# A change to a kernel

A Trainium2 kernel in raw Bass. Each change is traced through the code before it is run; then its result is given, and at the end why.

## The inputs

The reference program's inputs, by name, type and shape:

~~~text
L0_attn_x: float32 [1, 4096, 256]
L0_attn_ln_w: float32 [256]
L0_attn_ln_b: float32 [256]
L0_attn_W_in: float32 [256, 768]
L0_attn_conv_w: float32 [384, 3]
L0_attn_A: float32 [16, 16]
L0_attn_Bm: float32 [16, 384]
L0_attn_Cm: float32 [384, 16]
L0_attn_W_out: float32 [384, 256]
L0_ffn_sim_matrix: float32 [256, 16]
L0_ffn_gates: float32 [16]
L0_ffn_q_proj: float32 [16, 256, 128]
L0_ffn_k_proj: float32 [16, 256, 128]
L0_ffn_v_proj: float32 [16, 256, 128]
L0_ffn_o_proj: float32 [16, 128, 256]
L0_c: float32 [1, 256]
L0_wmod: float32 [256, 1536]
~~~

## The kernel

This version passes the check below. Parts that the changes do not touch are left out, as marked.

~~~python
from contextlib import ExitStack
import concourse.bass as bass
from concourse import mybir
F32 = mybir.dt.float32
F32R = mybir.dt.float32r
ALU = mybir.AluOpType
ACT = mybir.ActivationFunctionType
AX_X = mybir.AxisListType.X
def adaln_block_kernel(nc, x, ln_w, ln_b, w_in, conv_w, a_mat, a_mat_t, bm_t, cm_t, w_out,
                       sim, gates, q_proj, k_proj, v_proj, o_proj, cond, wmod, out):
    P = 128
    N, C = x.shape
    KC = C // P
    INNER = w_in.shape[1] // 2
    FI = INNER // P
    S = a_mat.shape[0]
    TAPS = conv_w.shape[1]
    E, _, H = q_proj.shape
    BT = 512
    TT = BT // P
    NB = N // BT
# ... lines 22 to 28 left out
    SCAN = BT.bit_length() - 1
    X2_COLS = TT * C
# ... lines 31 to 39 left out
    def wait(eng, sem, value):
        if not isinstance(value, int) or value > 0:
            eng.wait_ge(sem, value)
    class Link:
        def __init__(self, eng, sem, per):
            self.eng, self.sem, self.per, self.n, self.base = eng, sem, per, 0, 0
        def block(self, i, p):
            assert self.n in (0, self.per), (self.sem, self.n)
            self.n, self.base = 0, upto(i, p, self.per)
        def done(self, ins):
            ins.then_inc(self.sem, 1)
            self.n += 1
        def wait(self):
            self.eng.wait_ge(self.sem, self.base + self.n)
# ... lines 54 to 64 left out
    with ExitStack() as whole:
# ... lines 66 to 69 left out
        def sem(name):
            return whole.enter_context(nc.semaphore(name))
        sb = alloc(whole)
        ident = sb("ident", [P, P])
        ones_f = sb("ones_f", [P, P])
        ones_r = sb("ones_r", [1, P], F32R)
        modv = sb("modv", [P, 6, C])
# ... lines 77 to 79 left out
        ps = whole.enter_context(nc.psum_tensor("ps", [P, 8, 512], F32))
        memory = sb("memory", [P, 11 * C * TT + 768])
        taken = [0]
        def carve(shape, at=None):
            n = 1
            for d in shape:
                n *= d
            start = taken[0] if at is None else at
            taken[0] = max(taken[0], start + n)
            assert taken[0] <= memory.shape[1]
            flat = memory[:, start:start + n]
            if len(shape) == 1:
                return flat
            if len(shape) == 2:
                return flat.rearrange("p (a b) -> p a b", b=shape[1])
            return flat.rearrange("p (a b c) -> p a b c", b=shape[1], c=shape[2])
# ... lines 96 to 101 left out
        sg = carve([FI, BT])
        n2 = carve([TT, C], at=2 * X2_COLS)
        ht = carve([KC, BT], at=3 * X2_COLS)
        h2 = carve([TT, C])
        x2 = carve([TT, C])
        gy = carve([FI, BT])
        h2t = carve([KC, BT])
        wmod_at = taken[0]
        data = carve([FI, BT + TAPS - 1])
        cv = carve([FI, BT])
        wmod_ld = carve([KC, 6 * C], at=wmod_at)
        win = carve([KC, 2 * INNER], at=5 * X2_COLS)
# ... lines 114 to 120 stand in the diff
        win_hi = memory_r[:, 0:WIN_COLS].rearrange("p (k n) -> p k n", k=KC)
        win_lo = memory_r[:, WIN_COLS:2 * WIN_COLS].rearrange("p (k n) -> p k n", k=KC)
        xt_parts = memory_r[:, 2 * WIN_COLS:].rearrange("p (q l k n) -> p q l k n", q=2, l=2, k=KC)
        xt_hi = [xt_parts[:, q, 0] for q in range(2)]
        xt_lo = [xt_parts[:, q, 1] for q in range(2)]
# ... lines 126 to 131 left out
        w_hi = sb("w_hi", [P, KC, E, 3, H], F32R)
        w_lo = sb("w_lo", [P, KC, E, 3, H], F32R)
        wst = sb("wst", [P, 2, KC, 3, H])
        pad = 4 * S
        powers = sb("powers", [P, SCAN, pad + P])
# ... lines 137 to 140 left out
        sim_sq = sb("sim_sq", [P, KC, E])
        sig_gates = sb("sig_gates", [P, E])
        col_inv = sb("col_inv", [P, E])
        half_e = sb("half_e", [P, E])
        wout = sb("wout", [P, FI, C])
        cm_parts = sb("cm_parts", [3 * S, INNER], F32R)
        rank = sb("rank", [P, TT, E])
        c_col = sb("c_col", [P, KC])
        c_sig = sb("c_sig", [P, KC])
# ... lines 150 to 159 left out
        scan_s = [sb("scan_a", [P, GT]), sb("scan_b", [P, GT])]
        carry = sb("carry", [P, 1])
# ... lines 162 to 167 stand in the diff
        w_cur = sb("w_cur", [P, 2, TT, E])
        lg = sb("lg", [P, TT, E])
# ... lines 170 to 179 left out
        g_tmp = w_all[:].rearrange("p n e -> p (n e)").rearrange("p (g c) -> p g c", g=2)
        carriers = sem("carriers")
        params_in = sem("params_in")
# ... lines 183 to 189 stand in the diff
        sig_ready = sem("sig_ready")
        win_hi_ready = sem("win_hi_ready")
        cm_hi_ready = sem("cm_hi_ready")
        pre_dve = sem("pre_dve")
        sn_ready = sem("sn_ready")
# ... lines 195 to 200 stand in the diff
        col_ss = sem("col_ss")
        pow_mm = sem("pow_mm")
        pow_ready = sem("pow_ready")
# ... lines 204 to 209 left out
        ht_ready = sem("ht_ready")
        ht_lo_ready = sem("ht_lo_ready")
# ... lines 212 to 216 left out
        csig_ready = sem("csig_ready")
        u_ready = sem("u_ready")
        r_ready = sem("r_ready")
        bu_mm = sem("bu_mm")
        bu_ready = sem("bu_ready")
# ... lines 222 to 263 left out
        win_free = sem("win_free")
        STEPS = TT * E
# ... lines 266 to 280 stand in the diff
        def apart(eng):
            eng.sem_inc(carriers, 1)
        def pw_m(k, shift=0):
            return powers[:, k, pad - S * shift:pad - S * shift + P]
        with nc.Block() as block:
# ... lines 286 to 296 stand in the diff
                    (simt, sim.rearrange("(k p) e -> p k e", p=P)),
                    (sig_gates[:], gates.rearrange("(a e) -> a e", a=1).to_broadcast([P, E])),
# ... lines 299 to 302 left out
                assert len(params) == N_PARAMS
                for dst, src in params:
                    sp.dma_start(dst, src).then_inc(params_in, 16)
                sp.wait_ge(zeroed, 1)
                for g in range(NB):
# ... lines 308 to 319 stand in the diff
                    sp.dma_start(scan_s[0][:], bu_dram[bass.ds(i * 2 + p, 1)].rearrange("a p t -> p (a t)")
                                 ).then_inc(scan_in, 16)
                def states_round(i, p):
# ... lines 323 to 328 left out
                    for n, l in enumerate((0, 1, 0)):
                        sp.dma_start(st_parts[n * S:(n + 1) * S, :].bitcast(F32).rearrange("s (g t) -> s g t", g=NB),
                                     st_dram[l, bass.ds(i * 2 + p, 1)].rearrange("a (g s) t -> s (a g) t", s=S)
                                     ).then_inc(st_in, 16)
                def x2_store(i, p):
                    sp.wait_ge(x2_ready, upto(i, p, 1, 1))
                    sp.dma_start(tok_view(x2_dram)[:, tiles(i, p, 0, TT), :], x2).then_inc(x2_out, 16)
# ... lines 336 to 356 stand in the diff
                    if ahead >= 1:
                        states_round(*following(i, p))
                        x2_store(*following(i, p))
                    if ahead >= 2:
                        scan_load(i + 1, p)
                    if ahead == 0:
                        for g in range(NB):
                            if g == 0:
# ... lines 365 to 369 left out
                                sp.wait_ge(u_ready, NB)
# ... lines 371 to 386 left out
            def _(pool):
                nc.gpsimd.memset(powers_t, 0.0)
                nc.gpsimd.memset(powers[:], 0.0).then_inc(zeroed, 1)
# ... lines 390 to 392 left out
                nc.gpsimd.memset(ones_f[:], 1.0).then_inc(pool_const, 1)
                pool.wait_ge(pool_const, 1)
                nc.gpsimd.affine_select(out=ident[:], in_=ones_f[:], compare_op=ALU.is_equal, fill=0.0, base=0,
                                        pattern=[[1, P]], channel_multiplier=-1).then_inc(pool_const, 1)
                for e in range(E):
                    ins = nc.gpsimd.memset(rank[:, :, e], float(E - e))
                ins.then_inc(pool_const, 1)
                pool.wait_ge(col_ss, 1)
                nc.gpsimd.tensor_tensor(col_inv[:], col_inv[:], half_e[:], ALU.pow).then_inc(col_inv_ready, 1)
# ... lines 402 to 411 left out
                def low_hidden(i, p):
                    pool.wait_ge(ht_ready, upto(i, p, 1, 1))
                    nc.gpsimd.tensor_tensor(xt_lo[1 - p], ht, xt_hi[1 - p].bitcast(F32), ALU.subtract
                                            ).then_inc(ht_lo_ready, 1)
# ... lines 416 to 421 left out
                def residual(i, p):
                    pool.wait_ge(n2_ready, upto(i, p, 1, 1))
                    ga = modv[:, 2:3, :].to_broadcast([P, TT, C])
                    nc.gpsimd.tensor_tensor(hb, hb, ga, ALU.mult).then_inc(h_scaled, 1)
# ... lines 426 to 428 left out
                    nc.gpsimd.tensor_tensor(x2, xt, hb, ALU.add).then_inc(r_ready, 1)
                def conv_out(i, p):
                    pool.wait_ge(csig_ready, upto(i, p, 1, 1))
                    nc.gpsimd.tensor_tensor(sg, sg, cv, ALU.mult).then_inc(u_ready, 1)
                def row_norms(i, p):
# ... lines 434 to 436 left out
                    link_b.done(nc.gpsimd.tensor_scalar(sumsq[:], sumsq[:], 1e-24, None, ALU.max))
                    link_b.wait()
                    nc.gpsimd.tensor_tensor(inv_norm[:], sumsq[:], minus_half[:], ALU.pow
                                            ).then_inc(inv_norm_ready, 1)
                    pool.wait_ge(h2t_ready, upto(i, p, 1, 1))
# ... lines 442 to 451 stand in the diff
                        low_hidden(*a)
                    second_norm(*c)
                    row_norms(*c)
                    if ahead >= 2:
                        conv_out(*a)
                        residual(*a)
                pieces(2, (0, 0), (0, 1))
                def slot(i, p, ahead):
                    if ahead:
                        pieces(ahead, following(i, p), (i + 1, p))
# ... lines 462 to 478 stand in the diff
                    for k in range(KC):
                        nc.scalar.activation(ht[:, k], ps[:, X1 + k, :], ACT.Identity,
                                             bias=lnb[:, k:k + 1], scale=lnw[:, k:k + 1])
                        ins = nc.scalar.activation(xt_hi[1 - p][:, k], ps[:, X1 + k, :], ACT.Identity,
                                                   bias=lnb[:, k:k + 1], scale=lnw[:, k:k + 1])
                    ins.then_inc(ht_ready, 1)
                def project_out(i, p, first=False):
                    wait(act, conv_ready, upto(i, p, 1, 0))
                    wait(act, u_ready, upto(i, p, 1, 0))
                    if first:
                        act.wait_ge(mod_mm, 1)
                        nc.scalar.mul(data[:, :, 0:TAPS - 1], ident[:, 0:FI * (TAPS - 1)].rearrange(
                            "p (f j) -> p f j", f=FI), 0.0)
                    else:
                        nc.scalar.copy(data[:, :, 0:TAPS - 1], data[:, :, BT:BT + TAPS - 1]).then_inc(halo_ready, 1)
                        act.wait_ge(halo_ready, upto(i, p, 1, 0))
                    for f in range(2 * FI):
                        act.wait_ge(proj_mm, upto(i, p, 2 * FI, f + 1))
                        src = ps[:, X0 + (f + 2) % 3, :]
                        if f < FI:
                            nc.scalar.copy(data[:, f, TAPS - 1:], src)
                            nc.scalar.mul(cv[:, f], src, cw[:, f, TAPS - 1:TAPS]).then_inc(proj_evac, 1)
                        else:
                            if f == FI:
                                wait(act, out_mm, upto(i, p, 1, 0))
                            nc.scalar.activation(gy[:, f - FI], src, ACT.Sigmoid).then_inc(proj_evac, 1)
                def conv_sigmoid(i, p):
                    act.wait_ge(conv_ready, upto(i, p, 1, 1))
                    wait(act, bu_mm, upto(i, p, 1, 0))
                    act.wait_ge(ht_lo_ready, upto(i, p, 1, 1))
                    nc.scalar.activation(sg, cv, ACT.Sigmoid).then_inc(csig_ready, 1)
                def bu_store(i, p):
                    act.wait_ge(bu_mm, upto(i, p, 1, 1))
                    wait(act, bu_out, upto(i, p, 16, 0))
                    nc.scalar.copy(bu[:], ps[0:S, X1, :]).then_inc(bu_ready, 1)
                    act.wait_ge(bu_ready, upto(i, p, 1, 1))
# ... lines 515 to 524 left out
                def x_parts(i, p):
# ... lines 526 to 530 left out
                    if not (isinstance(i, int) and 2 * i + p == NB - 1):
                        act.wait_ge(proj_mm, upto(i, p, 2 * FI, 4 * FI))
                    nc.scalar.copy(xt_hi[p], src).then_inc(h2t_ready, 1)
                def exp(i, p):
                    act.wait_ge(shifted_ready, upto(i, p, 1, 1))
                    nc.scalar.activation(shifted[:], shifted[:], ACT.Exp).then_inc(exp_ready, 1)
                def evacuate(i, p, t):
                    act.wait_ge(qk_mm, upto(i, p, TT, t + 1))
                    wait(act, qk_out[t % 2], upto(i, p, 16 * TT // 2, 16 * (t // 2)))
                    nc.scalar.copy(qk_st[:, t % 2], ps[:, QK_BANK, 0:2 * P].rearrange("p (a n) -> p a n", a=2)
                                   ).then_inc(qk_ready, 1)
                    act.wait_ge(qk_ready, upto(i, p, TT, t + 1))
# ... lines 543 to 555 stand in the diff
                    tile(0)
                    if ahead >= 2:
                        project_out(*a)
                    tile(1)
                    row_squares(*c)
# ... lines 561 to 571 stand in the diff
                    else:
                        act.wait_ge(q_in, 16)
                        act.wait_ge(moe_mm, (NB - 1) * STEPS)
                        nc.scalar.copy(q_hi[:, 0], q_st[:, 0]).then_inc(q_hi_ready, 1)
                        for t in range(TT):
                            for g in (2 * t, 2 * t + 1):
                                if g < NB - 1:
                                    act.wait_ge(kv_in[g], 32)
                                    nc.scalar.copy(k_hi[:, g * BT:(g + 1) * BT], k_t[:, g * BT:(g + 1) * BT]
# ... lines 581 to 583 left out
                            act.wait_ge(qk_out[n], 16 * NB * TT // 2)
                            act.wait_ge(v_out[n], 16 * NB * TT // 2)
# ... lines 586 to 642 stand in the diff
                        ins = nc.vector.bn_stats(bst[:, n, t], src[:, t])
                    chain.done(ins)
# ... lines 645 to 663 left out
                def norm_piece(n, i, p):
                    if n == 0:
                        link.block(i, p)
                        dve.wait_ge(x_in, upto(i, p, 16, 16))
                        stats(xt, 0, link).then_inc(mv_ready, 1)
                    elif n == 1:
                        wait(dve, r_ready, upto(i, p, 1, 0))
                        dve.wait_ge(mv_ready, upto(i, p, 2, 1))
                        link.done(modulate(hb, xt, 0, 1))
                    elif n == 2:
                        link.wait()
                        dve.wait_ge(rs_ready, upto(i, p, 2, 1))
                        link.done(shift(hb, 0, 0))
                    elif n == 3:
                        link.wait()
                        stats(hb, 1, link).then_inc(mv_ready, 1)
                    else:
                        wait(dve, bu_mm, upto(i, p, 1, 0))
                        dve.wait_ge(rs_ready, upto(i, p, 2, 2))
                        normalize(n2, hb, 1).then_inc(n2_ready, 1)
                def conv_piece(j, i, p):
                    if j == 0:
                        taps.block(i, p)
                        dve.wait_ge(proj_evac, upto(i, p, 2 * FI, FI))
                    else:
                        taps.wait()
                    for f in range(FI):
                        ins = nc.vector.scalar_tensor_tensor(out=cv[:, f], in0=data[:, f, j:j + BT],
                                                             scalar=cw[:, f, j:j + 1], in1=cv[:, f],
                                                             op0=ALU.mult, op1=ALU.add)
                    if j < TAPS - 2:
                        taps.done(ins)
                    else:
                        ins.then_inc(conv_ready, 1)
# ... lines 698 to 702 left out
                def scan_step(k, i, p):
                    if k == 0 and isinstance(i, int) and i == 0 and p == 0:
                        dve.wait_ge(scan_in, 16)
                    dve.wait_ge(scan_mm, upto(i, p, SCAN, k + 1))
                    tt(scan_s[(k + 1) % 2][:], scan_s[k % 2][:], ps[:, X0, (k % 2) * GT:(k % 2 + 1) * GT], ALU.add
                       ).then_inc(scan_add, 1)
                def state_parts(i, p):
                    dve.wait_ge(scan_add, upto(i, p, SCAN, SCAN))
                    wait(dve, st_out, upto(i, p, 32, 0))
                    nc.vector.tensor_copy(s_parts[:, 0], scan_s[SCAN % 2][:]).then_inc(s_hi_ready, 1)
# ... lines 713 to 715 left out
                def gate_times_y(i, p):
                    dve.wait_ge(y_mm, upto(i, p, 1, 1))
                    dve.wait_ge(proj_evac, upto(i, p, 2 * FI, 2 * FI))
                    tt(gy, gy, ps[:, X0:X0 + FI, :], ALU.mult).then_inc(gy_ready, 1)
# ... lines 720 to 722 left out
                def x2_piece(n, i, p):
                    if n == 0:
# ... lines 725 to 727 left out
                        tt(x2, x2, out_ps, ALU.add).then_inc(x2_ready, 1)
# ... lines 729 to 750 left out
                def route_piece(n, i, p):
# ... lines 752 to 766 left out
                    elif n == 2:
                        link.wait()
                        tt(shifted[:], gated[:], wide(g_max[:]), ALU.subtract).then_inc(shifted_ready, 1)
# ... lines 770 to 815 left out
                NORM_PIECES, X2_PIECES, ROUTE_PIECES = 5, 5, 11
                def piece(n, kind, c, a, ahead):
# ... lines 818 to 825 left out
                    elif kind == "x2":
                        x2_piece(n, *c)
                    elif kind == "route":
                        route_piece(n, *c)
                def max_piece(n):
# ... lines 831 to 868 stand in the diff
                    for s in range(STEPS):
                        t, e = divmod(s, E)
                        dve.wait_ge(moe_mm, upto(i, p, STEPS, s + 1))
                        src, w, dst = ps[:, s % MOE_BANKS, 0:H3], w_cur[:, p, t, e:e + 1], acc[:, t % 2]
                        if e == 0:
                            wait(dve, qk_mm, upto(i, p, TT, t - 1))
                            wait(dve, v_out[t % 2], upto(i, p, 16 * TT // 2, 16 * (t // 2)))
                            ts(dst, src, w, None, ALU.mult).then_inc(moe_acc, 1)
                        else:
                            dve.wait_ge(moe_acc, upto(i, p, STEPS, s))
                            nc.vector.scalar_tensor_tensor(out=dst, in0=src, scalar=w, in1=dst,
                                                           op0=ALU.mult, op1=ALU.add).then_inc(moe_acc, 1)
                        if ahead:
# ... lines 882 to 888 left out
                            if s >= DVE_ROUTE and s - DVE_ROUTE < ROUTE_PIECES:
                                route_piece(s - DVE_ROUTE, *c)
                        elif s >= MAX_FROM and (s - MAX_FROM) % 2 == 1 and (s - MAX_FROM) // 2 < MAX_EARLY:
                            max_piece((s - MAX_FROM) // 2)
# ... lines 893 to 909 stand in the diff
                        for t in range(TT):
                            ins = nc.tensor.transpose(ps[:, X1 + k, t * P:(t + 1) * P],
                                                      n2[:, t, k * P:(k + 1) * P], ident[:])
                    ins.then_inc(n2_transposed, 1)
                def project(f, i, p):
                    if f == 0:
                        pe.wait_ge(ht_lo_ready, upto(i, p, 1, 1))
                        wait(pe, x2_ready, upto(i, p, 1, 0))
                    wait(pe, proj_evac, upto(i, p, 2 * FI, f - 2))
# ... lines 919 to 924 left out
                def input_term(i, p):
                    pe.wait_ge(u_ready, upto(i, p, 1, 1))
                    pe.wait_ge(proj_evac, upto(i, p, 2 * FI, 2 * FI))
# ... lines 928 to 932 left out
                def carry_piece(i, p):
                    pe.wait_ge(w_ready, upto(i, p, 1, 0))
                    pe.wait_ge(s_parts_ready, upto(i, p, 1, 0))
                    nc.tensor.matmul(ps[0:S, X0, P:P + 1], powers[:, 0, pad + P - S:pad + P],
                                     scan_s[SCAN % 2][:, GT - 1:GT], start=True, stop=True).then_inc(carry_mm, 1)
                def scan_piece(k, i, p, first=False):
                    d = 1 << k
                    if k:
                        pe.wait_ge(scan_add, upto(i, p, SCAN, k))
# ... lines 942 to 952 left out
                def y_piece(i, p, ahead):
                    pe.wait_ge(st_in, upto(i, p, 48, 48))
                    pe.wait_ge(bu_ready, upto(i, p, 1, 1))
                    if ahead >= 2:
                        pe.wait_ge(ht_ready, upto(i, p, 1, 2))
# ... lines 958 to 969 left out
                def h2_transposes(i, p):
                    pe.wait_ge(h2_ready, upto(i, p, 1, 1))
                    if not (isinstance(i, int) and 2 * i + p == NB - 1):
                        pe.wait_ge(proj_evac, upto(i, p, 2 * FI, 4 * FI))
# ... lines 974 to 985 left out
                def qk_transposes(i, p, t):
# ... lines 987 to 989 left out
                    nc.tensor.transpose(ps[:, QK_BANK, P:2 * P], acc[:, t % 2, H:2 * H], ident[:]).then_inc(qk_mm, 1)
                def max_piece(n):
# ... lines 992 to 995 left out
                    if n >= 2:
# ... lines 997 to 1019 stand in the diff
                out_piece(0, 0)
                for f in range(2 * FI):
# ... lines 1022 to 1026 left out
                pe.wait_ge(w_lo_ready, E)
                def slot(i, p, ahead):
                    c, a = following(i, p), (i + 1, p)
                    pe.wait_ge(xlo_ready, upto(i, p, 1, 1))
                    for s in range(STEPS):
                        t, e = divmod(s, E)
                        wait(pe, moe_acc, upto(i, p, STEPS, s - MOE_BANKS + 1))
                        rows = slice(t * P, (t + 1) * P)
                        for k in range(KC):
                            for n, (x_part, w_part) in enumerate(((xt_hi, w_hi), (xt_hi, w_lo), (xt_lo, w_hi))):
                                ins = nc.tensor.matmul(
                                    ps[:, s % MOE_BANKS, 0:H3], x_part[p][:, k, rows],
# ... lines 1039 to 1045 stand in the diff
                                carry_piece(*c)
                            if s in SCAN_AT:
                                scan_piece(SCAN_AT[s], *c)
                            if s == PE_Y:
                                y_piece(*c, ahead)
# ... lines 1051 to 1133 left out
        with nc.Block() as block:
# ... lines 1135 to 1153 left out
            def _(pool):
                def finish_tile(i, p, t):
                    pool.wait_ge(y_acc, upto(i, p, TT * E, (t + 1) * E))
                    wait(pool, out_done[t % 2], upto(i, p, 16 * TT // 2, 16 * (t // 2)))
                    nc.gpsimd.tensor_tensor(yo[:, t % 2], y[:, t % 2], modv[:, 5], ALU.mult).then_inc(yo_scaled, 1)
# ... lines 1159 to 1161 left out
                    nc.gpsimd.tensor_tensor(yo[:, t % 2], yo[:, t % 2], x2b[:, t], ALU.add).then_inc(yo_ready, 1)
# ... lines 1163 to 1182 left out
            def _(act):
# ... lines 1184 to 1186 left out
                def split_q(i, p):
                    act.wait_ge(q_in, upto(i, p, 16, 16))
                    nc.scalar.copy(q_hi[:, p], q_st[:, p]).then_inc(q_hi_ready, 1)
                def split_v(g):
                    act.wait_ge(kv_in[g], 32)
                    nc.scalar.copy(v_hi[:, g * TT:(g + 1) * TT], v_all[:, g * TT:(g + 1) * TT]).then_inc(v_hi_ready, 1)
                def max_row(i, p):
                    act.wait_ge(neg_mm, upto(i, p, 1, 1))
                    nc.scalar.copy(neg_row[:, p], ps[0:1, NEG_BANK, :]).then_inc(neg_row_ready, 1)
                def start():
                    last_keys = slice(N - BT, N)
                    act.wait_ge(kv_in[NB - 1], 32)
                    nc.scalar.copy(k_hi[:, last_keys], k_t[:, last_keys]).then_inc(k_hi_ready, 1)
# ... lines 1200 to 1203 left out
                def body(i, p, first, last):
                    more = not last and not (isinstance(i, int) and i == NB // 2 - 1)
                    for j in range(NT):
# ... lines 1207 to 1212 left out
                        if first and O_FROM <= j < O_FROM + E // 2:
                            pair = slice(2 * (j - O_FROM), 2 * (j - O_FROM) + 2)
                            nc.scalar.copy(o_hi[:, pair], o_stage[:, pair]).then_inc(o_hi_ready, 1)
# ... lines 1216 to 1228 left out
                    nc.scalar.copy(ot_hi[:, p], ps[:, O_BANK + p, :]).then_inc(ot_hi_ready, 1)
# ... lines 1230 to 1233 left out
            def _(dve):
# ... lines 1235 to 1272 left out
                def low_part(i, p, j):
                    dve.wait_ge(p_hi_ready, upto(i, p, NT, j + 1))
                    wait(dve, pv_mm, upto(i, p, NT, j - PB + 1))
                    nc.vector.tensor_tensor(p_lo[:, j % PB], pf[:, j % PB], p_hi[:, j % PB].bitcast(F32),
                                            ALU.subtract).then_inc(p_lo_ready, 1)
                def accumulate(i, p, j):
                    t, pair = divmod(j, PAIRS)
                    dve.wait_ge(o_mm, upto(i, p, NT, j + 1))
                    for n in range(2):
                        e = 2 * pair + n
                        src, w = ps[:, Y_BANK + j % 2, n * C:(n + 1) * C], w_out_s[:, p, t, e:e + 1]
                        if e == 0:
                            wait(dve, yo_ready, upto(i, p, TT, t - 1))
                            nc.vector.tensor_scalar(y[:, t % 2], src, w, None, ALU.mult).then_inc(y_acc, 1)
# ... lines 1287 to 1423 left out
~~~

## The check

Each version is built for the chip and then run in the instruction-level simulator with its race detector on. The run must end, and the outputs must be finite and agree with the reference within bounds. A version can fail by a data race, a semaphore race, a deadlock, NaN or inf, wrong values, a read of memory that it has not written, or a refusal by the build. The simulator fills memory that was never written with NaN and refuses most reads of bytes that still belong to an earlier tile.

## Change 1, to the kernel above

~~~diff
--- before.py
+++ after.py
@@ -114,7 +114,8 @@
         cm_ld = carve([INNER], at=4 * X2_COLS)[0:3 * S]
         c_bc = carve([KC, P], at=4 * X2_COLS + INNER)
         simt = carve([KC, E], at=4 * X2_COLS + INNER + KC * P)
-        powers_t = carve([2, P], at=6 * X2_COLS + FI * BT)
+        powers_t = carve([2, P], at=4 * X2_COLS + INNER + KC * P + KC * E)
+        w_third = carve([KC, 3, H], at=6 * X2_COLS + FI * BT)
         assert 2 * N <= taken[0]
         memory_r = sb("memory_r", [P, 4 * INNER * KC + 4 * KC * BT], F32R)
         WIN_COLS, XT_COLS = KC * 2 * INNER, KC * BT
@@ -162,6 +163,7 @@
         s_parts = sb("s_parts", [P, 2, GT], F32R)
         st_parts = sb("st_parts", [3 * S, BT], F32R)
         bu = sb("bu", [S, BT])
+        w_staged = [wst[:, 0], wst[:, 1], w_third]
         w_stage = wst[:].rearrange("p a k t h -> p (a k t h)")
         acc = w_stage[:, 0:2 * H3].rearrange("p (a n) -> p a n", a=2)
         qk_st = w_stage[:, 2 * H3:2 * H3 + 4 * P].rearrange("p (a b n) -> p a b n", a=2, b=2)
@@ -183,7 +185,9 @@
         zeroed = sem("zeroed")
         a_in = sem("a_in")
         x_in = sem("x_in")
-        w_in_sem = [sem("w_in0"), sem("w_in1")]
+        cond_in = sem("cond_in")
+        wmod_in = sem("wmod_in")
+        w_in_sem = [sem(f"w_in{n}") for n in range(3)]
         w_hi_ready = sem("w_hi_ready")
         w_lo_ready = sem("w_lo_ready")
         pool_const = sem("pool_const")
@@ -195,6 +199,7 @@
         wout_ready = sem("wout_ready")
         col_inv_ready = sem("col_inv_ready")
         mod_mm = sem("mod_mm")
+        mod_copied = sem("mod_copied")
         mod_ready = sem("mod_ready")
         parts_ready = sem("parts_ready")
         colnorm_mm = sem("colnorm_mm")
@@ -266,15 +271,16 @@
         MOE_BANKS, QK_BANK = 4, 7
         X0, X1, X2 = 4, 5, 6
         DVE_A, DVE_B, POOL_A, POOL_B = 4, 23, 2, 2
-        DVE_ROUTE = 45
-        N_PARAMS = 13
+        DVE_ROUTE = 46
+        N_PARAMS = 11
+        W_BUFS = len(w_staged)
         MAX_FROM, MAX_EARLY = 6, TT * (KG - 1)
         SCAN_AT = {1 + 2 * k: k for k in range(SCAN)}
-        PE_TRANSPOSE_N2, PE_Y, PE_OUT, PE_PROJECT, PE_TRANSPOSE_H2, PE_LOGITS, PE_BU = 19, 22, 26, 30, 39, 43, 48
+        PE_TRANSPOSE_N2, PE_Y, PE_OUT, PE_PROJECT, PE_TRANSPOSE_H2, PE_LOGITS, PE_BU = 19, 24, 27, 31, 40, 44, 49
         DVE_PIECES = {
             0: ("carry", 0), 2: ("norm", 0), 6: ("norm", 1), 9: ("norm", 2), 12: ("norm", 3), 15: ("norm", 4),
-            23: ("gate", 0), 28: ("x2", 0), 30: ("x2", 1), 32: ("x2", 2), 33: ("x2", 3), 36: ("x2", 4),
-            34: ("conv", 0), 38: ("conv", 1),
+            24: ("gate", 0), 29: ("x2", 0), 31: ("x2", 1), 33: ("x2", 2), 34: ("x2", 3), 37: ("x2", 4),
+            35: ("conv", 0), 39: ("conv", 1),
         }
         def tiles(i, p, t=0, n=1):
             return bass.ds(i * (2 * TT) + p * TT + t, n)
@@ -286,11 +292,11 @@
             @block.sync
             def _(sp):
                 xv = tok_view(x)
+                sp.dma_start(c_col[:], cond).then_inc(cond_in, 16)
                 sp.dma_start(xt, xv[:, 0:TT, :]).then_inc(x_in, 16)
+                sp.dma_start(wmod_ld, wmod.rearrange("(k p) n -> p k n", p=P)).then_inc(wmod_in, 16)
                 cm_rows = [(cm_ld[n * S:(n + 1) * S, :], cm_t) for n in range(3)]
                 params = [
-                    (c_col[:], cond),
-                    (wmod_ld, wmod.rearrange("(k p) n -> p k n", p=P)),
                     (lnw[:], ln_w),
                     (lnb[:], ln_b),
                     (win, w_in.rearrange("(k p) n -> p k n", p=P)),
@@ -308,12 +314,13 @@
                     rows = slice(S * g, S * g + S)
                     sp.dma_start(powers[rows, 0, pad + S * g:pad + S * g + S], a_mat_t).then_inc(a_in, 16)
                     sp.dma_start(powers_t[rows, 0, S * g:S * g + S], a_mat).then_inc(a_in, 16)
-                def load_w(e):
-                    if e >= 2:
-                        sp.wait_ge(w_lo_ready, e - 1)
-                    for t, proj in enumerate((q_proj, k_proj, v_proj)):
-                        sp.dma_start(wst[:, e % 2, :, t], proj[e].rearrange("(k p) h -> p k h", p=P)
-                                     ).then_inc(w_in_sem[e % 2], 16)
+                def load_w(e0, e1):
+                    for e in range(e0, e1):
+                        if e >= W_BUFS:
+                            sp.wait_ge(w_lo_ready, e - W_BUFS + 1)
+                        for t, proj in enumerate((q_proj, k_proj, v_proj)):
+                            sp.dma_start(w_staged[e % W_BUFS][:, :, t], proj[e].rearrange("(k p) h -> p k h", p=P)
+                                         ).then_inc(w_in_sem[e % W_BUFS], 16)
                 def scan_load(i, p):
                     sp.wait_ge(bu_out, upto(i, p, 16, 16))
                     wait(sp, s_parts_ready, upto(i, p, 1, 0))
@@ -336,21 +343,16 @@
                 def x_load(i, p):
                     sp.wait_ge(r_ready, upto(i, p, 1, 0))
                     sp.dma_start(xt, xv[:, tiles(i, p, 0, TT), :]).then_inc(x_in, 16)
-                for e in range(4):
-                    load_w(e)
+                load_w(0, 6)
                 x_load(0, 1)
-                for e in range(4, 6):
-                    load_w(e)
+                load_w(6, 9)
                 scan_load(0, 0)
+                load_w(9, 12)
                 states_round(0, 0)
-                for e in range(6, 9):
-                    load_w(e)
+                load_w(12, 15)
                 x2_store(0, 0)
-                for e in range(9, 12):
-                    load_w(e)
+                load_w(15, E)
                 scan_load(0, 1)
-                for e in range(12, E):
-                    load_w(e)
                 def slot(i, p, ahead):
                     if ahead >= 2:
                         x_load(i + 1, p)
@@ -442,10 +444,9 @@
                     nc.gpsimd.tensor_tensor(xt_lo[p], h2t, xt_hi[p].bitcast(F32), ALU.subtract
                                             ).then_inc(xlo_ready, 1)
                 first_norms(0, 0)
-                low_hidden(0, 0)
                 pool.wait_ge(win_free, 1)
+                pool.wait_ge(mod_ready, 1)
                 residual(0, 0)
-                conv_out(0, 0)
                 def pieces(ahead, c, a):
                     if ahead >= 2:
                         first_norms(*a)
@@ -462,17 +463,22 @@
                 slots(pool, slot)
             @block.scalar
             def _(act):
+                act.wait_ge(cond_in, 16)
+                nc.scalar.activation(c_sig[:], c_col[:], ACT.Sigmoid).then_inc(sig_ready, 1)
+                act.wait_ge(pool_const, 2)
+                nc.scalar.copy(ones_r[:], ones_f[0:1, :])
                 act.wait_ge(params_in, 16 * N_PARAMS)
-                nc.scalar.activation(c_sig[:], c_col[:], ACT.Sigmoid).then_inc(sig_ready, 1)
-                nc.scalar.activation(sig_gates[:], sig_gates[:], ACT.Sigmoid).then_inc(sig_ready, 1)
+                nc.scalar.activation(sig_gates[:], sig_gates[:], ACT.Sigmoid)
                 nc.scalar.copy(win_hi, win).then_inc(win_hi_ready, 1)
                 nc.scalar.copy(cm_parts[:], cm_ld).then_inc(cm_hi_ready, 1)
-                act.wait_ge(pool_const, 1)
-                nc.scalar.copy(ones_r[:], ones_f[0:1, :])
+                act.wait_ge(mod_mm, 1)
+                nc.scalar.copy(modv[:, 3], ps[:, X1, C:2 * C])
+                nc.scalar.copy(modv[:, 2], ps[:, X1, 0:C])
+                nc.scalar.copy(modv[:, 5], ps[:, X2, C:2 * C]).then_inc(mod_copied, 1)
                 def split_w(e0, e1):
                     for e in range(e0, e1):
-                        act.wait_ge(w_in_sem[e % 2], 16 * 3 * (e // 2 + 1))
-                        nc.scalar.copy(w_hi[:, :, e], wst[:, e % 2]).then_inc(w_hi_ready, 1)
+                        act.wait_ge(w_in_sem[e % W_BUFS], 16 * 3 * (e // W_BUFS + 1))
+                        nc.scalar.copy(w_hi[:, :, e], w_staged[e % W_BUFS]).then_inc(w_hi_ready, 1)
                 def hidden(i, p):
                     act.wait_ge(n2_transposed, upto(i, p, 1, 1))
                     wait(act, moe_mm, upto(i, p, STEPS, -2 * STEPS))
@@ -543,13 +549,13 @@
                     cols = bass.ds(i * (2 * BT) + p * BT + t * P, P)
                     act.dma_start(qk_dram[:, :, cols], qk_st[:, t % 2]).then_inc(qk_out[t % 2], 16)
                     act.dma_start(v_dram[cols, :], acc[:, t % 2, 2 * H:]).then_inc(v_out[t % 2], 16)
-                act.wait_ge(pool_const, 2)
-                split_w(0, 1)
+                split_w(0, 3)
                 hidden(0, 0)
                 project_out(0, 0, first=True)
                 conv_sigmoid(0, 0)
-                split_w(1, 4)
+                split_w(3, 6)
                 bu_store(0, 0)
+                split_w(6, 9)
                 def pieces(ahead, c, a, tile):
                     if ahead >= 2:
                         hidden(*a)
@@ -561,11 +567,16 @@
                     x_parts(*c)
                     if ahead >= 2:
                         conv_sigmoid(*a)
+                    exp(*c)
+                    if ahead >= 2:
                         bu_store(*a)
-                    exp(*c)
                     tile(2)
                     tile(3)
-                pieces(2, (0, 0), (0, 1), lambda t: split_w(4 + 3 * t, 7 + 3 * t))
+                def more_weights(t):
+                    split_w(9 + 3 * t, min(12 + 3 * t, E))
+                    if t == 1:
+                        act.wait_ge(w_lo_ready, 15)
+                pieces(2, (0, 0), (0, 1), more_weights)
                 def slot(i, p, ahead):
                     if ahead:
                         pieces(ahead, following(i, p), (i + 1, p), lambda t: evacuate(i, p, t))
@@ -586,57 +597,13 @@
                 slots(act, slot)
             @block.vector
             def _(dve):
-                pre = Link(dve, pre_dve, 0)
-                dve.wait_ge(params_in, 16 * N_PARAMS)
-                dve.wait_ge(sig_ready, 1)
-                pre.done(nc.vector.tensor_tensor(c_sig[:], c_sig[:], c_col[:], ALU.mult))
-                pre.wait()
-                for k in range(KC):
-                    ins = nc.vector.tensor_copy(c_bc[:, k, :], c_sig[:, k:k + 1].to_broadcast([P, P]))
-                pre.done(ins)
-                pre.done(nc.vector.tensor_tensor(sim_sq[:], simt, simt, ALU.mult))
-                dve.wait_ge(a_in, 16 * 2 * NB)
-                dve.wait_ge(pool_const, 2)
-                for blk in (powers[:, 0, pad:], powers_t[:, 0]):
-                    ins = nc.vector.tensor_tensor(blk, blk, ident[:], ALU.add)
-                ins.then_inc(pow_ready, 1)
-                dve.wait_ge(mod_mm, 1)
-                mod_ps = ps[:, X0:X0 + 3, :].rearrange("p b (h n) -> p (b h) n", h=2)
-                nc.vector.tensor_copy(modv[:, 0], mod_ps[:, 0])
-                nc.vector.tensor_scalar(modv[:, 1], mod_ps[:, 1], 1.0, None, ALU.add)
-                nc.vector.tensor_copy(modv[:, 3], mod_ps[:, 3])
-                nc.vector.tensor_scalar(modv[:, 4], mod_ps[:, 4], 1.0, None, ALU.add)
-                for n, g in enumerate((2, 5)):
-                    nc.vector.tensor_copy(modv[:, g], mod_ps[:, g])
-                    ins = nc.vector.tensor_scalar(g_tmp[:, n], mod_ps[:, g], 0.0, 2.0, ALU.is_ge, ALU.mult)
-                pre.done(ins)
-                pre.wait()
-                for n, g in enumerate((2, 5)):
-                    nc.vector.scalar_tensor_tensor(out=modv[:, g], in0=modv[:, g], scalar=-1.0,
-                                                   in1=modv[:, g], op0=ALU.mult, op1=ALU.max)
-                    ins = nc.vector.tensor_scalar(g_tmp[:, n], g_tmp[:, n], -1.0, None, ALU.add)
-                pre.done(ins)
-                pre.wait()
-                for n, g in enumerate((2, 5)):
-                    ins = nc.vector.scalar_tensor_tensor(out=modv[:, g], in0=modv[:, g], scalar=0.25,
-                                                         in1=g_tmp[:, n], op0=ALU.max, op1=ALU.mult)
-                ins.then_inc(mod_ready, 1)
-                dve.wait_ge(colnorm_mm, 1)
-                nc.vector.tensor_scalar(col_inv[:], ps[:, QK_BANK, 0:E], 1e-24, None, ALU.max).then_inc(col_ss, 1)
-                dve.wait_ge(win_hi_ready, 1)
-                nc.vector.tensor_tensor(win_lo, win, win_hi.bitcast(F32), ALU.subtract).then_inc(win_free, 1)
-                dve.wait_ge(cm_hi_ready, 1)
-                third = slice(2 * S, 3 * S)
-                nc.vector.tensor_tensor(cm_parts[third, :], cm_ld[third, :], cm_parts[third, :].bitcast(F32),
-                                        ALU.subtract).then_inc(parts_ready, 1)
-                dve.wait_ge(mod_ready, 1)
                 link, more = Link(dve, dve_a, DVE_A), Link(dve, dve_b, DVE_B)
                 taps = Link(dve, conv_link, TAPS - 2)
                 tt, tr, ts = nc.vector.tensor_tensor, nc.vector.tensor_reduce, nc.vector.tensor_scalar
                 def split_w(e0, e1):
                     for e in range(e0, e1):
                         dve.wait_ge(w_hi_ready, e + 1)
-                        tt(w_lo[:, :, e], wst[:, e % 2], w_hi[:, :, e].bitcast(F32), ALU.subtract
+                        tt(w_lo[:, :, e], w_staged[e % W_BUFS], w_hi[:, :, e].bitcast(F32), ALU.subtract
                            ).then_inc(w_lo_ready, 1)
                 def stats(src, n, chain):
                     for t in range(TT):
@@ -831,38 +798,94 @@
                     g, t = divmod(n, TT)
                     dve.wait_ge(max_mm, n + 1)
                     tr(mx[:, t, g:g + 1], ps[:, X0 + n % 2, :], AX_X, ALU.max).then_inc(max_red, 1)
-                for n in range(NORM_PIECES):
-                    norm_piece(n, 0, 0)
+                def pow_copy(k):
+                    dve.wait_ge(pow_mm, k)
+                    nc.vector.tensor_copy(powers[:, k, pad:], ps[:, QK_BANK, 0:P])
+                    nc.vector.tensor_copy(powers_t[:, k % 2], ps[:, QK_BANK, P:2 * P]).then_inc(pow_ready, 1)
+                pre = Link(dve, pre_dve, 0)
+                norm_piece(0, 0, 0)
+                dve.wait_ge(sig_ready, 1)
+                pre.done(tt(c_sig[:], c_sig[:], c_col[:], ALU.mult))
+                pre.wait()
+                for k in range(KC):
+                    ins = nc.vector.tensor_copy(c_bc[:, k, :], c_sig[:, k:k + 1].to_broadcast([P, P]))
+                pre.done(ins)
+                dve.wait_ge(a_in, 16 * 2 * NB)
+                dve.wait_ge(pool_const, 2)
+                for blk in (powers[:, 0, pad:], powers_t[:, 0]):
+                    ins = tt(blk, blk, ident[:], ALU.add)
+                ins.then_inc(pow_ready, 1)
+                dve.wait_ge(params_in, 16 * N_PARAMS)
+                pre.done(tt(sim_sq[:], simt, simt, ALU.mult))
+                dve.wait_ge(mod_mm, 1)
+                ts(modv[:, 1], ps[:, X0, C:2 * C], 1.0, None, ALU.add)
+                nc.vector.tensor_copy(modv[:, 0], ps[:, X0, 0:C])
+                pre.done(ts(modv[:, 4], ps[:, X2, 0:C], 1.0, None, ALU.add))
+                pre.wait()
+                norm_piece(1, 0, 0)
+                dve.wait_ge(colnorm_mm, 1)
+                ts(col_inv[:], ps[:, QK_BANK, 0:E], 1e-24, None, ALU.max).then_inc(col_ss, 1)
+                norm_piece(2, 0, 0)
+                pow_copy(1)
+                norm_piece(3, 0, 0)
+                pow_copy(2)
+                dve.wait_ge(win_hi_ready, 1)
+                tt(win_lo, win, win_hi.bitcast(F32), ALU.subtract).then_inc(win_free, 1)
+                norm_piece(4, 0, 0)
+                for k in range(3, 6):
+                    pow_copy(k)
+                dve.wait_ge(ht_ready, 1)
+                tt(xt_lo[1], ht, xt_hi[1].bitcast(F32), ALU.subtract).then_inc(ht_lo_ready, 1)
+                dve.wait_ge(mod_copied, 1)
+                for n, g in enumerate((2, 5)):
+                    ins = ts(g_tmp[:, n], modv[:, g], 0.0, 2.0, ALU.is_ge, ALU.mult)
+                pre.done(ins)
+                pre.wait()
+                for n, g in enumerate((2, 5)):
+                    nc.vector.scalar_tensor_tensor(out=modv[:, g], in0=modv[:, g], scalar=-1.0,
+                                                   in1=modv[:, g], op0=ALU.mult, op1=ALU.max)
+                    ins = ts(g_tmp[:, n], g_tmp[:, n], -1.0, None, ALU.add)
+                pre.done(ins)
+                pre.wait()
+                for n, g in enumerate((2, 5)):
+                    ins = nc.vector.scalar_tensor_tensor(out=modv[:, g], in0=modv[:, g], scalar=0.25,
+                                                         in1=g_tmp[:, n], op0=ALU.max, op1=ALU.mult)
+                ins.then_inc(mod_ready, 1)
+                split_w(0, 3)
+                for n in range(TAPS - 1):
+                    conv_piece(n, 0, 0)
+                for k in range(6, SCAN):
+                    pow_copy(k)
+                dve.wait_ge(csig_ready, 1)
+                tt(sg, sg, cv, ALU.mult).then_inc(u_ready, 1)
+                dve.wait_ge(cm_hi_ready, 1)
+                third = slice(2 * S, 3 * S)
+                tt(cm_parts[third, :], cm_ld[third, :], cm_parts[third, :].bitcast(F32), ALU.subtract
+                   ).then_inc(parts_ready, 1)
+                dve.wait_ge(mod_ready, 1)
                 tt(wout[:], wout[:], modv[:, 2:3, :].to_broadcast([P, FI, C]), ALU.mult).then_inc(wout_ready, 1)
                 dve.wait_ge(col_inv_ready, 1)
                 for k in range(KC):
                     ins = tt(sn[:, k], simt[:, k], col_inv[:], ALU.mult)
                 ins.then_inc(sn_ready, 1)
-                for k in range(1, SCAN):
-                    dve.wait_ge(pow_mm, k)
-                    nc.vector.tensor_copy(powers[:, k, pad:], ps[:, QK_BANK, 0:P])
-                    nc.vector.tensor_copy(powers_t[:, k % 2], ps[:, QK_BANK, P:2 * P]).then_inc(pow_ready, 1)
-                split_w(0, 1)
-                for n in range(TAPS - 1):
-                    conv_piece(n, 0, 0)
-                split_w(1, 4)
-                norm_piece(0, 0, 1)
-                norm_piece(1, 0, 1)
+                for n in range(NORM_PIECES):
+                    norm_piece(n, 0, 1)
+                    if n == 0:
+                        split_w(3, 6)
+                split_w(6, 9)
                 for k in range(SCAN):
                     scan_step(k, 0, 0)
                 state_parts(0, 0)
-                for n in range(2, NORM_PIECES):
-                    norm_piece(n, 0, 1)
+                split_w(9, 12)
                 gate_times_y(0, 0)
-                split_w(4, 7)
                 for n in range(X2_PIECES):
                     x2_piece(n, 0, 0)
                 for n in range(TAPS - 1):
                     conv_piece(n, 0, 1)
-                split_w(7, 10)
+                split_w(12, 15)
                 for n in range(ROUTE_PIECES):
                     route_piece(n, 0, 0)
-                split_w(10, E)
+                split_w(15, E)
                 def slot(i, p, ahead):
                     c, a = following(i, p), (i + 1, p)
                     dve.wait_ge(w_ready, upto(i, p, 1, 1))
@@ -893,17 +916,23 @@
                 slots(dve, slot)
             @block.tensor
             def _(pe):
-                pe.wait_ge(pre_dve, 3)
+                pe.wait_ge(pre_dve, 2)
+                pe.wait_ge(wmod_in, 16)
                 for b in range(3):
                     for k in range(KC):
                         ins = nc.tensor.matmul(ps[:, X0 + b, :], c_bc[:, k, :], wmod_ld[:, k, b * BT:(b + 1) * BT],
                                                start=(k == 0), stop=(k == KC - 1))
                 ins.then_inc(mod_mm, 1)
-                pe.wait_ge(pool_const, 2)
+                pe.wait_ge(pre_dve, 3)
                 for k in range(KC):
                     ins = nc.tensor.matmul(ps[:, QK_BANK, 0:E], ones_f[:], sim_sq[:, k, :],
                                            start=(k == 0), stop=(k == KC - 1))
                 ins.then_inc(colnorm_mm, 1)
+                def next_power(k):
+                    pe.wait_ge(pow_ready, k)
+                    m, mt = powers[:, k - 1, pad:], powers_t[:, (k - 1) % 2]
+                    nc.tensor.matmul(ps[:, QK_BANK, 0:P], mt, m, start=True, stop=True)
+                    nc.tensor.matmul(ps[:, QK_BANK, P:2 * P], m, mt, start=True, stop=True).then_inc(pow_mm, 1)
                 def n2_transposes(i, p):
                     pe.wait_ge(n2_ready, upto(i, p, 1, 1))
                     for k in range(KC):
@@ -997,23 +1026,24 @@
                         pe.wait_ge(max_red, n - 1)
                     nc.tensor.matmul(ps[:, X0 + n % 2, :], q_hi[:, 0, t * P:(t + 1) * P], k_hi[:, g * BT:(g + 1) * BT],
                                      start=True, stop=True).then_inc(max_mm, 1)
-                pe.wait_ge(mod_ready, 1)
+                pe.wait_ge(col_ss, 1)
+                for k in range(1, 3):
+                    next_power(k)
+                pe.wait_ge(mod_copied, 1)
                 n2_transposes(0, 0)
+                for k in range(3, 6):
+                    next_power(k)
                 pe.wait_ge(win_free, 1)
                 for f in range(2 * FI):
                     project(f, 0, 0)
-                pe.wait_ge(col_ss, 1)
-                for k in range(1, SCAN):
-                    pe.wait_ge(pow_ready, k)
-                    m, mt = powers[:, k - 1, pad:], powers_t[:, (k - 1) % 2]
-                    nc.tensor.matmul(ps[:, QK_BANK, 0:P], mt, m, start=True, stop=True)
-                    nc.tensor.matmul(ps[:, QK_BANK, P:2 * P], m, mt, start=True, stop=True).then_inc(pow_mm, 1)
+                for k in range(6, SCAN):
+                    next_power(k)
                 input_term(0, 0)
+                pe.wait_ge(bu_ready, 1)
+                n2_transposes(0, 1)
                 pe.wait_ge(pow_ready, SCAN)
                 for k in range(SCAN):
                     scan_piece(k, 0, 0, first=True)
-                pe.wait_ge(bu_ready, 1)
-                n2_transposes(0, 1)
                 pe.wait_ge(parts_ready, 1)
                 pe.wait_ge(wout_ready, 1)
                 y_piece(0, 0, 2)
@@ -1039,7 +1069,7 @@
                                     w_part[:, k, e].rearrange("p t h -> p (t h)"),
                                     start=(k == 0 and n == 0), stop=(k == KC - 1 and n == 2))
                         ins.then_inc(moe_mm, 1)
-                        if e == 2 and t:
+                        if e == 3 and t:
                             qk_transposes(i, p, t - 1)
                         if ahead:
                             if s == 0:
~~~

### Trace

1. Inventory, in diff order.
- `powers_t` moves to `4 * X2_COLS + INNER + KC * P + KC * E`; new `w_third` takes its old place; `w_staged` holds three buffers.
- New semaphores `cond_in`, `wmod_in`, `mod_copied`; three `w_in` semaphores.
- Slot constants move by one; `N_PARAMS` 13 to 11.
- SP: cond, x and wmod are loaded first; weight loads are regrouped.
- Pool: loses `low_hidden(0,0)` and `conv_out(0,0)`; gains a `mod_ready` wait.
- ACT: early sigmoid, three modv copies from banks X1 and X2, regrouped splits, `exp` before `bu_store`.
- DVE: the prologue is interleaved, with the first `xt_lo[1]` and `sg` products.
- PE: waits on `wmod_in`; the powers are spread out; `n2_transposes(0,1)` precedes the scan; `qk_transposes` moves to e == 3.

2. Layout. Halves of a 512-column bank give C = 256, so X2_COLS = 1024 and KC = 2; `at=` offsets fit FI = 3, H = 128, and 64 steps fit E = 16. Then sg/n2 2048, ht 3072, h2 4096, x2/win 5120, gy 6144, h2t 7680..8704, data/wmod 8704. `cm_ld` is 4096..4480, `c_bc` to 4736, `simt` to 4768, `powers_t` 4768..5024: no overlap with win. `w_third` is 7680..8448, inside h2t.

3. Is `powers_t` overwritten by h2 too early? Its last reader is `next_power(8)`, and `pow_copy(8)` on DVE waits for `pow_mm` 8. `x2_piece(n,0,0)` follows on DVE. Pool's memset precedes `zeroed`, which SP awaits before the a_mat DMAs. Closed.

4. Does `x_parts(0,0)` write h2t while `w_third` is in use? Buffer 2 holds e = 2, 5, 8, 11, 14. `more_weights(1)` ends in `act.wait_ge(w_lo_ready, 15)`, so e = 14 is loaded, split and subtracted before `x_parts`. e = 15 goes to buffer 0. `more_weights(2)` splits 15; `more_weights(3)` is range(18,16), empty. Closed by that wait.

5. Weight semaphores. Load e = 3 waits for `w_lo_ready` 1, load 5 for 3, load 14 for 12, load 15 for 13. ACT waits 48 per use: e = 15 waits for 288 on semaphore 0. Reuse of a semaphore follows the old contents' subtraction, so two loads do not share a count in flight, which the Trainium skill's DMA page warns about.

6. Start-up deadlock? SP sends 11 params, both removed ones having their own semaphores. DVE: `norm_piece(0)`, c_sig (pre 1), c_bc (pre 2), pow_ready 1, sim_sq (pre 3). PE: pre 2 and wmod, `mod_mm`, pre 3, `colnorm_mm`. DVE: modv 1, 0, 4 (pre 4), norm 1, then `col_ss`. Pool waits for `col_ss` before `first_norms(0,0)`, so norm 2, which needs `rs_ready`, comes after its source. `next_power(1)` needs `col_ss` and pow_ready 1; `pow_copy(1)` and `(2)` match. ACT posts `win_hi_ready` before its `mod_mm` wait. Norm 4 gives `n2_ready`; PE transposes after `mod_copied`, then powers 3..5. No cycle.

7. Continuing: ACT `split_w(0,3)` needs only free loads, then `hidden(0,0)` gives `ht_ready`; DVE writes `xt_lo[1]` (same index as `1 - p` for p = 0). Projection follows, conv, powers 6..8 reaching pow_ready 9, csig, `u_ready` 1. ACT `split_w(3,6)` needs `w_lo_ready` 1..3, already given by DVE `split_w(0,3)`. `x_load(0,1)` needs `r_ready` 1, from Pool after `mod_ready`. DVE `split_w(3,6)` follows norm 0 of (0,1), whose load precedes weights 6..8.

8. Later prologue: loads 9..11 need w_lo 9 from `split_w(6,9)`; `scan_load` precedes them on SP, so the scan can run. Loads 12..14 need w_lo 12 from DVE `split_w(9,12)`, before `gate_times_y`. `states_round` precedes those loads and needs only the scan. ACT's wait for w_lo 15 needs DVE through x2 and conv of (0,1); `project_out(0,1)` precedes it on ACT. Could x2 pieces need `row_squares`? Formerly ACT `split_w(7,10)` at the same point needed load 9, hence w_lo 8, from DVE after x2; so that dependence cannot exist. Closed.

9. Two engines on one semaphore: `ht_lo_ready` and `u_ready` get count 1 from DVE and later counts from Pool. Pool's `low_hidden(0,1)` needs `hidden(0,1)`, which ACT issues after its own wait for `ht_lo_ready` 1. Pool's `conv_out(0,1)` needs csig 2, where ACT waits for `bu_mm` 1, itself after `u_ready` 1. Ordered.

10. modv halves: bank X1 gives 2 and 3, X2 gives 4 and 5, X0 gives 0 and 1: correct. The sign work waits for `mod_copied`. `residual(0,0)` gained the `mod_ready` wait its gate needs, and `win_free` protects x2 over win.

11. Bank sharing: ACT reads `ps[:, X2, C:2 * C]` and DVE reads `ps[:, X2, 0:C]`, both after `mod_mm` with no order between them. The Trainium skill's PSUM page says that on silicon even two reads by ScalarE and VectorE of one bank and quadrant collide. Does the check see it? Neither access writes, so as a memory race there is no conflict; whether the simulator flags read with read is not shown. This stays open. Later PE writes to X2 wait for `mod_copied` and `n2_ready`.

12. `sig_gates` loses its increment. Later ACT increments cover it, ScalarE being strict FIFO per the Trainium skill. A left-out wait for `sig_ready` 2 would hang; none is printed.

13. Slot shifts: y 24, gate 24, out 27, x2 29, project 31..36, H2 40, logits 44, route 46..56, BU 49, qk at 19, 35, 51 keep their gaps. At s = 24 DVE's gate waits for PE work that needs no later DVE step. `exp` needs `shifted_ready` at DVE step 48 and nothing from `bu_store`; evacuation 2 at 51 comes after. At s = 32 DVE needs `qk_mm` 1, given at 19.

14. Forecast: no certain fault appears. The riskiest reuse, `w_third` under h2t, is closed by `act.wait_ge(w_lo_ready, 15)`. The remaining risk is the unordered pair of reads of bank X2, a possible bank conflict; a pass is more likely than not.

Verdict before the run: it passes the check (chance of passing: 60 in 100).

### Result

The version failed with a data race.

~~~text
PsumBankConflict: PSUM bank conflict (core 0): Activation READ(ps) and the earlier DVE READ(ps) both use PSUM bank 6, partitions 0-31, and nothing orders them: the earlier instruction is DVE instruction #17 and engine Activation is only synchronized with DVE instructions through #11.
Prior Instruction I-1916 : DVE TensorScalarPtr out=[dt.float32@modv_set+1024:[[1536, 128], [1, 256]]] in=[dt.float32@ps_set+3072:[[4096, 128], [1, 256]], 1] op0=AluOpType.add reverse0=False op1=AluOpType.bypass reverse1=False apply_transpose=False is_tensor_scalar_addr=False is_scalar_tensor_tensor=False is_tensor_tensor_scan=False negate_second_output=False  update:S[pre_dve]++1
Current Instruction I-902 : ACT TensorCopy out=[dt.float32@modv_set+1280:[[1536, 128], [1, 256]]] in=[dt.float32@ps_set+3328:[[4096, 128], [1, 256]]]  update:S[mod_copied]++1
~~~

## Trying a fix

Step 11 found it: bank 6 is `X2`; DVE instruction #17 fills `modv[:, 4]` and posts the fourth `pre_dve`, while ACT's copy into `modv[:, 5]` knows DVE only through #11. ACT must wait for `pre_dve` 4 before that copy.

~~~diff
--- before.py
+++ after.py
@@ -475,4 +475,5 @@
                 nc.scalar.copy(modv[:, 3], ps[:, X1, C:2 * C])
                 nc.scalar.copy(modv[:, 2], ps[:, X1, 0:C])
+                act.wait_ge(pre_dve, 4)
                 nc.scalar.copy(modv[:, 5], ps[:, X2, C:2 * C]).then_inc(mod_copied, 1)
                 def split_w(e0, e1):
~~~

The fourth `pre_dve` is posted by the DVE read itself, so the ACT read follows it. DVE reaches it without any ACT step after `sig_ready`, so no cycle arises. The fifth post comes after `mod_copied`, hence after the new wait. Banks X0 and X1 have one reader each here. What remains is a fault hidden behind this one, such as the moved `exp`, the scan order or a left-out wait for `sig_ready`; a pass is likely. Chance of passing: 79 in 100.

The patched version passed the check.

The run confirms that the wait for `pre_dve` 4 removes the conflict and that no other fault shows in this check; the patched version was not run on a chip. The patch cures the fault: the awaited increment sits on the DVE read itself. All of the change stays, but ACT's last copy and `mod_copied` now come after DVE's read of `X2`, so those two reads no longer may overlap.

## Why change 1 failed

The message and the Trainium skill's PSUM page give the same rule: two engines in one bank and quadrant need an order, even when both read and their columns are disjoint. Before the change DVE alone read all six parts of `mod_ps`, so one engine's queue kept these reads apart. On a chip the page measures such overlapping reads as raising `PSUM_COLLISION` with wrong data; whether these two would overlap was not run.

The trace in hindsight. Step 11 found the pair and the rule, then weakened both with "Neither access writes, so as a memory race there is no conflict": that is true of the bytes, but it does not clear two engines in one bank. It left the rest open. The check as printed does not name PSUM bank conflicts, but the run reports one as a data race, and the PSUM page includes reads against reads. That page, with the missing wait, made a failure the better forecast. Step 14 then demoted an established unordered pair to a "remaining risk" and wrote "no certain fault appears".

Step 1's "Slot constants move by one" and step 13's "keep their gaps" are also false, though without a part in this failure: `PE_Y` moves by two, from 22 to 24, the gate moves by one, from 23 to 24, and `PE_TRANSPOSE_N2` stays at 19.

Step 10 checked halves and values of the same copies and called them correct without asking which engine reads each bank. Step 6 holds, and it carries the repair: its count gives `pre_dve` 4 to the copy of part 4, and DVE reaches that count without any ACT step after `sig_ready`, so ACT can wait for it without a cycle.

To carry over. When PSUM evacuation is divided between ScalarE and VectorE, list the bank of every access on each engine; two accesses by different engines to one bank and quadrant need an order through semaphores, even when both are reads and their columns are disjoint.
